# A change to a kernel

A Trainium2 kernel in Tile for eight cores. Each change is traced through the code before it is run; then its result is given, and at the end why.

## The inputs

From the reference program:

~~~python
kernel_name = 'mk_perceiver_d1_seqx_r4_670a15'
~~~

The reference program's inputs, by name, type and shape, before any split over the cores:

~~~text
x: bfloat16 [4, 256, 256]
ctx_1024: bfloat16 [4, 4096, 256]
L0_xattn_w1_w: bfloat16 [256, 256]
L0_xattn_w1_b: bfloat16 [256]
L0_xattn_w2_w: bfloat16 [256, 512]
L0_xattn_w2_b: bfloat16 [256]
L0_attn_q_w: bfloat16 [256, 256]
L0_attn_q_b: bfloat16 [256]
L0_attn_k_w: bfloat16 [256, 256]
L0_attn_k_b: bfloat16 [256]
L0_attn_v_w: bfloat16 [256, 256]
L0_attn_v_b: bfloat16 [256]
L0_attn_o_w: bfloat16 [256, 256]
L0_attn_o_b: bfloat16 [256]
L0_ffn_gate_w: bfloat16 [8, 256]
L0_ffn_wg: bfloat16 [8, 1024, 256]
L0_ffn_wu: bfloat16 [8, 1024, 256]
L0_ffn_wd: bfloat16 [8, 256, 1024]
~~~

## The kernel

This version passes the check below.

~~~python
import ml_dtypes
import numpy as np
from concourse import bass, mybir
from concourse.replica_groups import get_hbm_peer
BF = mybir.dt.bfloat16
F32 = mybir.dt.float32
I32 = mybir.dt.int32
ACTF = mybir.ActivationFunctionType
OP = mybir.AluOpType
AX = mybir.AxisListType
GROUPS = [list(range(8))]
NEG = -1.0e30
CAP = 64
def input_shard_spec():
    pair = ("core_a", "core_b")
    return {
        "x": (pair, None, None),
        "ctx_1024": (pair, "hbm", None),
    }
def kernel(tc, ins, outs):
    nc = tc.nc
    PE = nc.tensor
    V = nc.vector
    A = nc.scalar
    G = nc.gpsimd
    ident_np = np.eye(128, dtype=np.float32)
    tri_np = np.triu(np.ones((128, 128), np.float32), 1)
    iota_np = np.tile(np.arange(1, 129, dtype=np.float32)[None, :], (128, 1))
    parity = (np.arange(128) // 16) % 2
    par_np = np.stack([1 - parity, parity], axis=1).astype(np.float32)
    const_np = np.concatenate([ident_np, tri_np, iota_np, par_np], axis=1).astype(ml_dtypes.bfloat16)
    q = np.arange(128) % 64
    blk = np.arange(128) // 64
    k = np.arange(128)
    ok = (k[None, :] >= q[:, None]) & (k[None, :] <= q[:, None] + 64)
    first = ok & ((blk[:, None] == 1) | (k[None, :] >= 64))
    mask_np = np.where(np.stack([first, ok]), 0.0, NEG).astype(ml_dtypes.bfloat16)
    const_d = nc.inline_tensor(const_np, name="const_tab")
    mask_d = nc.inline_tensor(mask_np, name="mask_tab")
    with (
        tc.tile_pool(name="sb", bufs=1) as sb,
        tc.tile_pool(name="wk", bufs=2) as wk,
        tc.tile_pool(name="pS", bufs=2, space=bass.MemoryType.PSUM) as pS,
        tc.tile_pool(name="pT", bufs=4, space=bass.MemoryType.PSUM) as pT,
    ):
        def T(shape, dt, name):
            return sb.tile(shape, dt, name=name)
        def ps2(name="s"):
            return pS.tile([128, 1024], F32, name=name, tag="s")
        def ps(name="m"):
            return pT.tile([128, 512], F32, name=name, tag="t")
        def pt(name="t"):
            return pT.tile([128, 512], F32, name=name, tag="t")[:].bitcast(BF)
        A.preload_act_table_set("natural_log_exp_and_others")
        pid = nc.sync.partition_id()
        half = pid % 2
        cst = T([128, 386], BF, "cst")
        x_bf = T([128, 2, 256], BF, "x_bf")
        ctx = T([128, 16, 256], BF, "ctx")
        w1T = T([128, 2, 256], BF, "w1T")
        ctxT = T([128, 2, 2048], BF, "ctxT")
        w2T = T([128, 4, 256], BF, "w2T")
        wT = {nm: T([128, 2, 256], BF, "wT_" + nm) for nm in ("q", "k", "v", "o")}
        wgT = T([128, 2, 1024], BF, "wgT")
        wuT = T([128, 2, 1024], BF, "wuT")
        wdT = T([128, 8, 256], BF, "wdT")
        mask = T([128, 128], BF, "mask")
        wsrc = {nm: ins[f"L0_ffn_{nm}"] for nm in ("wg", "wu", "wd")}
        xin = ins["x"][0]
        csrc = ins["ctx_1024"][0]
        A.dma_start(out=cst[:], in_=const_d[:, :])
        nc.sync.dma_start(out=x_bf[:, 0, :], in_=xin[bass.ds(half * 128, 128), :])
        nc.sync.dma_start(out=x_bf[:, 1, :], in_=xin[bass.ds(128 - half * 128, 128), :])
        nc.sync.dma_start_transpose(out=w1T[:], in_=ins["L0_xattn_w1_w"][:, :])
        for i in range(4):
            nc.sync.dma_start_transpose(out=ctxT[:, :, 512 * i : 512 * i + 512], in_=csrc[512 * i : 512 * i + 512, :])
        cnat = csrc.rearrange("(n p) d -> p n d", p=128)
        for i in range(2):
            nc.sync.dma_start(out=ctx[:, 8 * i : 8 * i + 8, :], in_=cnat[:, 8 * i : 8 * i + 8, :])
        nc.sync.dma_start_transpose(out=w2T[:], in_=ins["L0_xattn_w2_w"][:, :])
        nc.sync.dma_start(out=mask[:], in_=mask_d[bass.ds(half, 1), :, :].rearrange("a p k -> (a p) k"))
        for nm in ("q", "k", "v", "o"):
            nc.sync.dma_start_transpose(out=wT[nm][:], in_=ins[f"L0_attn_{nm}_w"][:, :])
        for nm, dst in (("wg", wgT), ("wu", wuT), ("wd", wdT)):
            nc.sync.dma_start_transpose(out=dst[:], in_=wsrc[nm][bass.ds(pid, 1), :, :].rearrange("a r c -> (a r) c"))
        b1r = T([2, 128], BF, "b1r")
        G.dma_start(out=b1r[:], in_=ins["L0_xattn_w1_b"].rearrange("(n p) -> n p", p=128))
        def expert_view(nm, e):
            return wsrc[nm][bass.ds(e, 1), :, :].rearrange("a (n p) d -> p (a n) d", p=128)
        brow = T([6, 128], BF, "brow")
        b2r = T([1, 256], BF, "b2r")
        obr = T([1, 256], BF, "obr")
        gaten = T([8, 256], BF, "gaten")
        G.dma_start(out=b2r[:], in_=ins["L0_xattn_w2_b"].rearrange("(a n) -> a n", a=1))
        for r, nm in ((0, "v"), (2, "q"), (4, "k")):
            G.dma_start(out=brow[r : r + 2, :], in_=ins[f"L0_attn_{nm}_b"].rearrange("(n p) -> n p", p=128))
        G.dma_start(out=obr[:], in_=ins["L0_attn_o_b"].rearrange("(a n) -> a n", a=1))
        G.dma_start(out=gaten[:], in_=ins["L0_ffn_gate_w"][:, :])
        ident = cst[:, 0:128]
        tri = cst[:, 128:256]
        iota = cst[:, 256:384]
        ones = T([128, 128], BF, "ones")
        V.memset(ones[:], 1.0)
        one = ones[0:1, :]
        zero = T([128, 512], BF, "zero")
        V.memset(zero[:], 0.0)
        epsb = T([128, 1], F32, "epsb")
        V.memset(epsb[:], 1e-5)
        def tr(dst, src):
            PE.transpose(dst, src, ident[0 : src.shape[0], 0 : src.shape[0]])
        def warm(n, pool=ps):
            p = pool("warm")
            for _ in range(n):
                PE.matmul(p[:, 0:512], lhsT=zero[:, 0:128], rhs=zero[:], start=True, stop=True)
        def rstd(src, nm):
            st = wk.tile([128, 6], F32, name="st" + nm)
            mv = wk.tile([128, 2], F32, name="mv" + nm)
            rs = wk.tile([128, 1], F32, name="rs" + nm)
            V.bn_stats(out=st[:], in_=src)
            V.bn_aggr(out=mv[:], in_=st[:])
            A.activation(rs[:], mv[:, 1:2], ACTF.Ln, bias=epsb[:, 0:1])
            A.activation(rs[:], rs[:], ACTF.Exp, scale=-0.5)
            return mv, rs
        def layernorm(src, dst, nm):
            mv, rs = rstd(src, nm)
            V.tensor_scalar(dst, src, mv[:, 0:1], rs[:, 0:1], OP.subtract, OP.mult)
        h1 = T([128, 2, 256], BF, "h1")
        b1c = T([128, 2], F32, "b1c")
        h1T = T([128, 2, 256], BF, "h1T")
        bfT = T([128, 2, 256], BF, "bfT")
        negm = T([128, 2, 2], F32, "negm")
        ssum = T([128, 2, 2, 2], F32, "ssum")
        negM = T([128, 2], F32, "negM")
        av = T([128, 2, 2], F32, "av")
        cv = T([128, 2, 2], F32, "cv")
        stot = T([128, 2], F32, "stot")
        rtot = T([128, 2], F32, "rtot")
        lse = T([128, 2], F32, "lse")
        zA = T([128, 130], F32, "zA")
        zB = T([128, 128], F32, "zB")
        rA = T([128, 130], F32, "rA")
        rB = T([128, 128], F32, "rB")
        zs = {1: zA[:].bitcast(BF)[:, 0:256], 0: zB[:].bitcast(BF)}
        zr = {0: rA[:].bitcast(BF)[:, 0:256], 1: rB[:].bitcast(BF)}
        units = [(1, 0), (1, 1), (0, 0), (0, 1)]
        cps, sps, pr, ptp, prT, ozp, oTt, z0 = {}, {}, {}, {}, {}, {}, {}, {}
        def s_mm(u):
            t, kh = units[u]
            sps[u] = ps2()
            for c in range(2):
                for dc in range(2):
                    k0 = 1024 * kh + 512 * c
                    PE.matmul(sps[u][:, 512 * c : 512 * c + 512], lhsT=bfT[:, dc, t * 128 : t * 128 + 128], rhs=ctxT[:, dc, k0 : k0 + 512], start=dc == 0, stop=dc == 1)
        def s_max(u):
            t, kh = units[u]
            V.tensor_reduce(negm[:, t, kh : kh + 1], sps[u][:], AX.X, OP.max, negate=True)
        def s_exp(u, c):
            t, kh = units[u]
            if c == 0:
                pr[u] = wk.tile([128, 8, 128], BF, name="pr")
            A.activation(
                pr[u][:, 4 * c : 4 * c + 4, :].rearrange("p a b -> p (a b)"), sps[u][:, 512 * c : 512 * c + 512], ACTF.Exp,
                bias=negm[:, t, kh : kh + 1], accum_out=ssum[:, t, kh, c : c + 1],
            )
        def stats_max(t):
            V.tensor_tensor(negM[:, t : t + 1], negm[:, t, 0:1], negm[:, t, 1:2], OP.min)
            A.activation(av[:, t, :], negm[:, t, :], ACTF.Exp, bias=negM[:, t : t + 1], scale=-1.0)
        def stats_sum(t):
            V.tensor_mul(ssum[:, t], av[:, t, :].unsqueeze(2).to_broadcast([128, 2, 2]), ssum[:, t])
            V.tensor_reduce(stot[:, t : t + 1], ssum[:, t].rearrange("p a b -> p (a b)"), AX.X, OP.add)
        def stats_end(t):
            A.activation(lse[:, 1 - t : 2 - t], stot[:, t : t + 1], ACTF.Ln)
            V.reciprocal(rtot[:, t : t + 1], stot[:, t : t + 1])
            V.tensor_scalar_mul(cv[:, t, :], av[:, t, :], rtot[:, t : t + 1])
            V.tensor_sub(zA[:, 129 - t : 130 - t], lse[:, 1 - t : 2 - t], negM[:, t : t + 1])
        def pt_mm(u, c):
            if c == 0:
                ptp[u] = pt("pp")
                prT[u] = wk.tile([128, 8, 128], BF, name="prT")
            for j in range(4 * c, 4 * c + 4):
                tr(ptp[u][:, j * 128 : j * 128 + 128], pr[u][:, j, :])
        def pt_cp(u, c, op):
            op(prT[u][:, 4 * c : 4 * c + 4, :].rearrange("p a b -> p (a b)"), ptp[u][:, 512 * c : 512 * c + 512])
        def o_mm(u):
            t, kh = units[u]
            ozp[u] = ps("oz")
            for dc in range(2):
                for j in range(8):
                    PE.matmul(ozp[u][:, dc * 128 : dc * 128 + 128], lhsT=ctx[:, 8 * kh + j, dc * 128 : dc * 128 + 128], rhs=prT[u][:, j, :], start=j == 0, stop=j == 7)
            oTt[u] = wk.tile([128, 2, 128], BF, name="oT")
        def o_cp(u):
            A.copy(oTt[u][:].rearrange("p a b -> p (a b)"), ozp[u][:, 0:256])
        def z_mm(u):
            for dc in range(2):
                PE.matmul(ozp[u][:, 256:512], lhsT=oTt[u][:, dc, :], rhs=w2T[:, 2 + dc, :], start=dc == 0, stop=dc == 1)
        def z_out(u):
            t, kh = units[u]
            if kh == 0:
                z0[t] = wk.tile([128, 256], F32, name="z0")
                A.mul(z0[t][:], ozp[u][:, 256:512], cv[:, t, 0:1])
            else:
                V.scalar_tensor_tensor(zs[t], ozp[u][:, 256:512], cv[:, t, 1:2], z0[t][:], OP.mult, OP.add)
        def send(dst, src, stream):
            with tc.collective(replica_groups=GROUPS, shared_outs=[dst[:]], sems=1, stream=stream) as cc:
                (recv,) = cc.sems
                for arm in tc.SwitchCoreId(engines=[mybir.EngineType.Pool], n=128):
                    peer = get_hbm_peer(arm.pa)
                    cc.remote_dma(
                        dst[:], src[:], remote_sem=recv, pid=peer.peer_pid,
                        routing_id=peer.peer_routing_id, dma_engine_mask=peer.peer_dma_mask,
                    )
                cc.wait_inc(recv, 16, acquire=[dst[:]])
        gT = T([128, 2, 8], BF, "gT")
        pm = T([128, 2], F32, "pm")
        bcol = T([128, 6], F32, "bcol")
        bvb = T([128, 2], BF, "bvb")
        bqm = T([128, 2], F32, "bqm")
        obr2 = T([1, 256], BF, "obr2")
        cb = T([128, 2], F32, "cb")
        wp = T([128, 2], F32, "wp")
        wo = T([128, 2], F32, "wo")
        dg = T([128, 3, 128], BF, "dg")
        x1 = T([128, 2, 256], BF, "x1")
        h2 = T([128, 2, 256], BF, "h2")
        h2T = T([128, 2, 192], BF, "h2T")
        QT = T([128, 2, 2, 128], BF, "QT")
        KT = T([128, 2, 192], BF, "KT")
        Va = T([128, 2, 16, 32], BF, "Va")
        G.memset(Va[:], 1.0)
        nm4 = T([128, 4, 4], BF, "nm4")
        Pw = T([128, 4, 4, 128], BF, "Pw")
        PwT = T([128, 16, 128], BF, "PwT")
        rec = T([128, 16, 1], F32, "rec")
        att = T([128, 16, 16], BF, "att")
        attT = T([128, 2, 128], BF, "attT")
        x2 = T([128, 256], BF, "x2")
        x2T = T([128, 2, 128], BF, "x2T")
        h3 = T([128, 256], BF, "h3")
        top = T([128, 8], F32, "top")
        sel = T([128, 8], BF, "sel")
        pos = T([128, 8], F32, "pos")
        S0 = T([128, 8, CAP], BF, "S0")
        nv1 = T([128, 1], F32, "nv1")
        ew = T([128, 8], F32, "ew")
        den = T([128, 1], F32, "den")
        wgt = T([128, 8], F32, "wgt")
        wov = T([128, 8], F32, "wov")
        cntf = T([1, 1], F32, "cntf")
        cnti = T([1, 1], I32, "cnti")
        W0 = T([128, 4, 8, 16], BF, "W0")
        W0T = T([128, 4, 128], BF, "W0T")
        xs = T([128, 8, 2, CAP], BF, "xs")
        xe = T([128, 8, 2, CAP], BF, "xe")
        gsum = T([8, 1], F32, "gsum")
        gcen = T([8, 256], BF, "gcen")
        gscr = T([8, 256], BF, "gscr")
        def expert_part(k, raw, dst, ops, p=None, halves=(0, 1)):
            if p is None:
                p = pt("ep")
            src, out, m = raw[k // 2], dst[k // 2], k % 2
            for i in [4 * h + n for h in halves for n in range(4)]:
                if k < 4:
                    tr(p[:, i * 128 : i * 128 + 128], src[:, i, m * 128 : m * 128 + 128])
                else:
                    tr(p[:, i * 128 : i * 128 + 128], src[:, i % 2, (4 * m + i // 2) * 128 : (4 * m + i // 2) * 128 + 128])
            for h in halves:
                view = out[:, m, 512 * h : 512 * h + 512] if k < 4 else out[:, 4 * m + 2 * h : 4 * m + 2 * h + 2, :].rearrange("p a b -> p (a b)")
                ops[h](view, p[:, 512 * h : 512 * h + 512])
        basep = {}
        def make_base(t):
            basep[t] = ps("bs")
            PE.matmul(basep[t][:, 0:256], lhsT=one, rhs=b2r[:], start=True, stop=False)
            PE.matmul(basep[t][:, 0:256], lhsT=ident, rhs=x_bf[:, t, :], start=False, stop=False)
            for dc in range(2):
                PE.matmul(basep[t][:, 0:256], lhsT=h1T[:, dc, t * 128 : t * 128 + 128], rhs=w2T[:, dc, :], start=False, stop=False)
        DV, AC = V.tensor_copy, A.copy
        eng = mybir.EngineType
        with tc.manual_schedule(engines={eng.PE, eng.Activation, eng.DVE}):
            G.tensor_scalar(pm[:], cst[:, 384:386], 0.25, None, OP.mult)
            warm(6, ps2)
            ln = {t: rstd(x_bf[:, t, :], f"a{t}") for t in (1, 0)}
            for t in (1, 0):
                V.tensor_scalar(h1[:, t, :], x_bf[:, t, :], ln[t][0][:, 0:1], ln[t][1][:, 0:1], OP.subtract, OP.mult)
            hp, bp = {}, {}
            def bf_tr(t):
                hp[t] = pt("hp")
                for dc in range(2):
                    tr(hp[t][:, dc * 128 : dc * 128 + 128], h1[:, t, dc * 128 : dc * 128 + 128])
            def bf_cp(t):
                DV(h1T[:, :, t * 128 : t * 128 + 128], hp[t][:, 0:256].rearrange("p (a b) -> p a b", a=2))
            def bf_mm(t, p):
                bp[t] = p
                for kc in range(2):
                    for dc in range(2):
                        PE.matmul(p[:, kc * 128 : kc * 128 + 128], lhsT=w1T[:, dc, kc * 128 : kc * 128 + 128], rhs=h1T[:, dc, t * 128 : t * 128 + 128], start=dc == 0, stop=dc == 1)
            def bf_out(t):
                for kc in range(2):
                    V.tensor_scalar(bfT[:, kc, t * 128 : t * 128 + 128], bp[t][:, kc * 128 : kc * 128 + 128], b1c[:, kc : kc + 1], 1.0 / 16.0, OP.add, OP.mult)
            bf_tr(1)
            tr(hp[1][:, 512:514], b1r[:])
            bf_cp(1)
            DV(b1c[:], hp[1][:, 512:514])
            bf_mm(1, ps2("bp"))
            bf_tr(0)
            bf_out(1)
            s_mm(0)
            bf_cp(0)
            s_max(0)
            bf_mm(0, ps("bp"))
            s_mm(1)
            s_exp(0, 0)
            s_exp(0, 1)
            bf_out(0)
            s_max(1)
            pt_mm(0, 0)
            pt_mm(0, 1)
            pt_cp(0, 0, DV)
            pt_cp(0, 1, DV)
            s_exp(1, 0)
            s_mm(2)
            s_exp(1, 1)
            s_max(2)
            o_mm(0)
            stats_max(1)
            o_cp(0)
            pt_mm(1, 0)
            pt_mm(1, 1)
            pt_cp(1, 0, DV)
            pt_cp(1, 1, DV)
            s_mm(3)
            s_exp(2, 0)
            s_exp(2, 1)
            stats_sum(1)
            s_max(3)
            z_mm(0)
            o_mm(1)
            stats_end(1)
            o_cp(1)
            pt_mm(2, 0)
            pt_mm(2, 1)
            pt_cp(2, 0, DV)
            pt_cp(2, 1, DV)
            s_exp(3, 0)
            s_exp(3, 1)
            z_out(0)
            z_mm(1)
            stats_max(0)
            z_out(1)
            btp = pt()
            tr(btp[:, 0:6], brow[:])
            A.copy(bcol[:], btp[:, 0:6])
            A.copy(bvb[:], btp[:, 0:2])
            A.activation(gscr[:], gaten[:], ACTF.Copy, scale=-1.0 / 256.0, accum_out=gsum[:])
            G.tensor_scalar(gcen[:], gaten[:], gsum[:, 0:1], None, OP.add)
            o_mm(2)
            o_cp(2)
            pt_mm(3, 0)
            pt_mm(3, 1)
            pt_cp(3, 0, DV)
            stats_sum(0)
            pt_cp(3, 1, DV)
            stats_end(0)
            send(rA, zA, "pairA")
            z_mm(2)
            z_out(2)
            make_base(0)
            o_mm(3)
            V.tensor_scalar_mul(bqm[:], pm[:], bcol[:, 3:4])
            make_base(1)
            qwp = pt("gp")
            for dc in range(2):
                tr(qwp[:, dc * 8 : 8 + dc * 8], gcen[:, dc * 128 : dc * 128 + 128])
            for t in range(2):
                V.tensor_sub(cb[:, t : t + 1], zA[:, 129 - t : 130 - t], rA[:, 128 + t : 129 + t])
            V.tensor_scalar_min(cb[:], cb[:], 80.0)
            A.activation(cb[:], cb[:], ACTF.Exp)
            o_cp(3)
            A.copy(gT[:].rearrange("p a b -> p (a b)"), qwp[:, 0:16])
            V.tensor_scalar_add(wp[:], cb[:], 1.0)
            V.reciprocal(wp[:], wp[:])
            V.tensor_mul(wo[:], wp[:], cb[:])
            V.tensor_scalar_mul(dg[:, 0, :], ident, wp[:, 0:1])
            V.tensor_scalar_mul(dg[:, 1, :], ident, wo[:, 1:2])
            V.tensor_scalar_mul(dg[:, 2, :], ident, wp[:, 1:2])
            z_mm(3)
            PE.matmul(basep[0][:, 0:256], lhsT=dg[:, 0, :], rhs=zr[0], start=False, stop=True)
            PE.matmul(basep[1][:, 0:256], lhsT=dg[:, 1, :], rhs=zs[1], start=False, stop=False)
            z_out(3)
            send(rB, zB, "pairB")
            V.scalar_tensor_tensor(x1[:, 0, :], zs[0], wo[:, 0:1], basep[0][:, 0:256], OP.mult, OP.add)
            sw = [ps2("sw") for _ in range(2)]
            sb_ = [sw[j // 2][:, 512 * (j % 2) : 512 * (j % 2) + 512] for j in range(4)]
            for j in range(2):
                PE.matmul(sb_[j], lhsT=ident, rhs=mask[:].unsqueeze(1).to_broadcast([128, 4, 128]), start=True, stop=True)
            PE.matmul(basep[1][:, 0:256], lhsT=dg[:, 2, :], rhs=zr[1], start=False, stop=True)
            for j in range(2, 4):
                PE.matmul(sb_[j], lhsT=ident, rhs=mask[:].unsqueeze(1).to_broadcast([128, 4, 128]), start=True, stop=True)
            ln = {0: rstd(x1[:, 0, :], "b0"), 1: rstd(basep[1][:, 0:256], "b1")}
            V.tensor_scalar(h2[:, 0, :], x1[:, 0, :], ln[0][0][:, 0:1], ln[0][1][:, 0:1], OP.subtract, OP.mult)
            V.tensor_scalar(h2[:, 1, :], basep[1][:, 0:256], ln[1][0][:, 0:1], ln[1][1][:, 0:1], OP.subtract, OP.mult)
            hp = pt()
            for dc in range(2):
                tr(hp[:, dc * 128 : dc * 128 + 128], h2[:, 0, dc * 128 : dc * 128 + 128])
            V.tensor_copy(h2T[:, :, 64:192], hp[:, 0:256].rearrange("p (a b) -> p a b", a=2))
            hp = pt()
            for dc in range(2):
                tr(hp[:, dc * 128 : dc * 128 + 128], h2[:, 1, dc * 128 : dc * 128 + 128])
            V.tensor_copy(h2T[:, :, 0:64], hp[:, 0:256].rearrange("p (a b) -> p a b", a=2)[:, :, 64:128])
            qps = [ps("qp") for _ in range(2)]
            for c in range(2):
                for dc in range(2):
                    PE.matmul(qps[c][:, 0:128], lhsT=wT["q"][:, dc, c * 128 : c * 128 + 128], rhs=h2T[:, dc, 64:192], start=dc == 0, stop=dc == 1)
            kps = [ps("kp") for _ in range(2)]
            for c in range(2):
                for dc in range(2):
                    PE.matmul(kps[c][:, 0:192], lhsT=wT["k"][:, dc, c * 128 : c * 128 + 128], rhs=h2T[:, dc, :], start=dc == 0, stop=dc == 1)
            for e in range(2):
                V.tensor_scalar(QT[:, 0, e, :], qps[0][:, 0:128], bcol[:, 2:3], pm[:, e : e + 1], OP.add, OP.mult)
                A.activation(QT[:, 1, e, :], qps[1][:, 0:128], ACTF.Identity, bias=bqm[:, e : e + 1], scale=pm[:, e : e + 1])
            V.tensor_scalar_add(KT[:, 0, :], kps[0][:, 0:192], bcol[:, 4:5])
            A.activation(KT[:, 1, :], kps[1][:, 0:192], ACTF.Identity, bias=bcol[:, 5:6])
            for j in range(4):
                for c in range(2):
                    for e in range(2):
                        for sq in range(2):
                            PE.matmul(
                                sb_[j][sq * 64 : sq * 64 + 64, (2 * c + e) * 128 : (2 * c + e) * 128 + 128],
                                lhsT=QT[32 * j : 32 * j + 32, c, e, sq * 64 : sq * 64 + 64],
                                rhs=KT[32 * j : 32 * j + 32, c, sq * 64 : sq * 64 + 128],
                                start=False, stop=True, skip_group_check=True,
                            )
            vp = ps("vp")
            for sq in (1, 0):
                for dc in range(2):
                    PE.matmul(vp[:, sq * 256 : sq * 256 + 256], lhsT=h2T[:, dc, sq * 64 : sq * 64 + 128], rhs=wT["v"][:, dc, :], start=dc == 0, stop=dc == 1)
            for sq in range(2):
                A.copy(Va[:, sq, :, 0:16], vp[:, sq * 256 : sq * 256 + 256].rearrange("p (h d) -> p h d", d=16))
            wpt = {}
            def w_sub(j):
                PE.matmul(sb_[j], lhsT=ident, rhs=nm4[:, j, :].unsqueeze(2).to_broadcast([128, 4, 128]), start=False, stop=True, skip_group_check=True)
            def w_exp(j):
                A.activation(Pw[:, j].rearrange("p a b -> p (a b)"), sb_[j], ACTF.Exp)
            def w_tr(j, op):
                p = pt("wpt")
                for g in range(4):
                    tr(p[:, g * 128 : g * 128 + 128], Pw[:, j, g, :])
                op(PwT[:, 4 * j : 4 * j + 4, :].rearrange("p a b -> p (a b)"), p[:, 0:512])
            def w_pv(j):
                for g in range(4):
                    hd = 8 * (g // 2) + 2 * j + g % 2
                    for sq in range(2):
                        PE.matmul(po[sq * 64 : sq * 64 + 64, hd, 0:17], lhsT=PwT[:, 4 * j + g, sq * 64 : sq * 64 + 64], rhs=Va[:, sq, hd, 0:17], start=True, stop=True)
            for j in range(4):
                V.tensor_reduce(nm4[:, j, :], sb_[j].rearrange("p (g n) -> p g n", g=4), AX.X, OP.max, negate=True)
            w_sub(0)
            w_sub(1)
            obp = ps("obp")
            for dc in range(2):
                PE.matmul(obp[0:1, 0:256], lhsT=bvb[:, dc : dc + 1], rhs=wT["o"][:, dc, :], start=dc == 0, stop=dc == 1)
            w_exp(0)
            w_exp(1)
            w_sub(2)
            w_sub(3)
            V.tensor_add(obr2[:], obp[0:1, 0:256], obr[:])
            w_tr(0, V.tensor_copy)
            w_exp(2)
            w_exp(3)
            w_tr(1, V.tensor_copy)
            po = ps("pw")[:].rearrange("p (h d) -> p h d", d=32)
            w_pv(0)
            w_tr(2, V.tensor_copy)
            w_pv(1)
            w_tr(3, V.tensor_copy)
            w_pv(2)
            w_pv(3)
            warm(1)
            V.reciprocal(rec[:], po[:, :, 16:17])
            V.tensor_mul(att[:], po[:, :, 0:16], rec[:].to_broadcast([128, 16, 16]))
            px = ps("px")
            PE.matmul(px[:, 0:256], lhsT=ident, rhs=x1[:, 0, :], start=True, stop=False)
            PE.matmul(px[:, 0:256], lhsT=one, rhs=obr2[:], start=False, stop=False)
            ap_ = pt()
            for dc in range(2):
                tr(ap_[:, dc * 128 : dc * 128 + 128], att[:].rearrange("p h d -> p (h d)")[:, dc * 128 : dc * 128 + 128])
            V.tensor_copy(attT[:].rearrange("p a b -> p (a b)"), ap_[:, 0:256])
            for dc in range(2):
                PE.matmul(px[:, 0:256], lhsT=attT[:, dc, :], rhs=wT["o"][:, dc, :], start=False, stop=dc == 1)
            A.copy(x2[:], px[:, 0:256])
            ln3 = rstd(px[:, 0:256], "c")
            xp = pt()
            for dc in range(2):
                tr(xp[:, dc * 128 : dc * 128 + 128], x2[:, dc * 128 : dc * 128 + 128])
            V.tensor_copy(x2T[:].rearrange("p a b -> p (a b)"), xp[:, 0:256])
            pl = ps("pl")
            warm(1)
            for dc in range(2):
                PE.matmul(pl[:, 0:8], lhsT=x2T[:, dc, :], rhs=gT[:, dc, :], start=dc == 0, stop=dc == 1)
            warm(2)
            V.max(out=top[:], in_=pl[:, 0:8])
            V.tensor_scalar(sel[:], pl[:, 0:8], top[:, 1:2], None, OP.is_ge)
            V.tensor_scalar(h3[:], x2[:], ln3[0][:, 0:1], ln3[1][:, 0:1], OP.subtract, OP.mult)
            pc = ps("pc")
            PE.matmul(pc[:, 0:8], lhsT=tri, rhs=sel[:], start=True, stop=True)
            warm(2)
            V.scalar_tensor_tensor(pos[:], pc[:, 0:8], 1.0, sel[:], OP.add, OP.mult)
            dp = [ps("dp") for _ in range(2)]
            for hh in range(2):
                V.tensor_tensor(
                    S0[:, 4 * hh : 4 * hh + 4, :], iota[:, 0:CAP].unsqueeze(1).to_broadcast([128, 4, CAP]),
                    pos[:, 4 * hh : 4 * hh + 4].unsqueeze(2).to_broadcast([128, 4, CAP]), OP.is_equal,
                )
                for hc in range(2):
                    PE.matmul(dp[hc][:, 256 * hh : 256 * hh + 256], lhsT=h3[:, hc * 128 : hc * 128 + 128], rhs=S0[:, 4 * hh : 4 * hh + 4, :].rearrange("p e s -> p (e s)"), start=True, stop=True)
            V.tensor_copy(xs[:, :, 0, :], dp[0][:].rearrange("p (e s) -> p e s", e=8))
            A.copy(xs[:, :, 1, :], dp[1][:].rearrange("p (e s) -> p e s", e=8))
            PE.matmul(pc[0:1, 16:24], lhsT=ones[:, 0:1], rhs=sel[:], start=True, stop=True)
            warm(1)
            V.tensor_scalar(nv1[:], top[:, 0:1], ln3[1][:, 0:1], -1.0, OP.mult, OP.mult)
            A.activation(ew[:], pl[:, 0:8], ACTF.Exp, bias=nv1[:, 0:1], scale=ln3[1][:, 0:1])
            V.tensor_reduce(cntf[:], pc[0:1, 16:24], AX.X, OP.max)
            V.tensor_copy(cnti[:], cntf[:])
            V.tensor_mul(wgt[:], ew[:], sel[:])
            V.tensor_reduce(den[:], wgt[:], AX.X, OP.add)
            V.reciprocal(den[:], den[:])
            V.tensor_scalar_mul(wgt[:], wgt[:], den[:, 0:1])
            V.tensor_scalar(wov[:], pos[:], float(CAP), None, OP.is_gt)
            V.tensor_mul(wov[:], wov[:], wgt[:])
            V.tensor_mul(
                W0[:].rearrange("p c e s -> p e c s"), S0[:].rearrange("p e (c s) -> p e c s", s=16),
                wgt[:].unsqueeze(2).unsqueeze(3).to_broadcast([128, 8, 4, 16]),
            )
            A.preload_act_table_set("silu_and_others")
            warm(1)
        with tc.collective(replica_groups=GROUPS, shared_outs=[xe[:]], sems=1, stream="disp") as cc:
            (recv,) = cc.sems
            inc = cc.remote_dma_broadcast_einops(
                xe[:].rearrange("p r c s -> p r (c s)"), xs[:].rearrange("p e c s -> p e (c s)"),
                remote_sem=recv, rearrange="R p S f -> S p R f",
            )
            cc.wait_inc(recv, inc, acquire=[xe[:]])
        hid = T([128, 8, 512], BF, "hid")
        with tc.manual_schedule(engines={eng.PE, eng.Activation, eng.DVE}):
            for ic in range(8):
                if ic % 2 == 0:
                    pp = ps2("gu")
                    pg, pu = pp[:, 0:512], pp[:, 512:1024]
                else:
                    pg, pu = ps("g")[:], ps("u")[:]
                for w, dst in ((wgT, pg), (wuT, pu)):
                    for hc in range(2):
                        PE.matmul(dst, lhsT=w[:, hc, ic * 128 : ic * 128 + 128], rhs=xe[:, :, hc, :].rearrange("p r (c s) -> p c r s", s=16), start=hc == 0, stop=hc == 1)
                sg = wk.tile([128, 512], BF, name="sg")
                A.activation(sg[:], pg, ACTF.Silu)
                V.tensor_mul(hid[:, ic, :], sg[:], pu)
                if ic == 3:
                    wtp = pt()
                    for c in range(4):
                        tr(wtp[:, c * 128 : c * 128 + 128], W0[:, c].rearrange("p e s -> p (e s)"))
                    A.copy(W0T[:].rearrange("p a b -> p (a b)"), wtp[:, 0:512])
        ys = T([128, 4, 256], BF, "ys")
        ye = T([128, 4, 256], BF, "ye")
        for c in range(4):
            p = ps()
            for ic in range(8):
                PE.matmul(p[:, 0:256], lhsT=hid[:, ic, 128 * c : 128 * c + 128], rhs=wdT[:, ic, :], start=ic == 0, stop=ic == 7)
            (V.tensor_copy if c % 2 == 0 else A.copy)(ys[:, c, :], p[:, 0:256])
        for k in range(2):
            part = ye[:, 2 * k : 2 * k + 2, :]
            with tc.collective(replica_groups=GROUPS, shared_outs=[part], sems=1, stream=f"ret{k}") as cc:
                (recv,) = cc.sems
                inc = cc.remote_dma_broadcast_einops(part, ys[:, 2 * k : 2 * k + 2, :], remote_sem=recv, rearrange="R (S p) c f -> S (R p) c f")
                cc.wait_inc(recv, inc, acquire=[part])
        cnt = nc.values_load(cnti[0:1, 0:1], engines=[eng.PE, eng.Activation, eng.DVE, eng.SP, eng.Pool], min_val=0, max_val=128)
        with tc.If(cnt > CAP):
            h3T2 = T([128, 2, 128], BF, "h3T2")
            acc = T([128, 256], F32, "acc")
            V.tensor_copy(acc[:], x2[:])
            p = pt()
            for dc in range(2):
                tr(p[:, dc * 128 : dc * 128 + 128], h3[:, dc * 128 : dc * 128 + 128])
            V.tensor_copy(h3T2[:].rearrange("p a b -> p (a b)"), p[:, 0:256])
            with tc.For_i(0, 8, 1) as e:
                raw = {}
                for nm, shape in (("wg", [128, 8, 256]), ("wu", [128, 8, 256]), ("wd", [128, 2, 1024])):
                    raw[nm] = wk.tile(shape, BF, name="raw_" + nm)
                    nc.sync.dma_start(out=raw[nm][:], in_=expert_view(nm, e))
                gt = wk.tile([128, 2, 1024], BF, name="ov_g")
                ut = wk.tile([128, 2, 1024], BF, name="ov_u")
                dt_ = wk.tile([128, 8, 256], BF, name="ov_d")
                for k in range(6):
                    expert_part(k, (raw["wg"], raw["wu"], raw["wd"]), (gt, ut, dt_), (V.tensor_copy, A.copy))
                hd_ = wk.tile([128, 8, 128], BF, name="ov_h")
                for ic in range(8):
                    pg, pu = ps("g"), ps("u")
                    for w, dst in ((gt, pg), (ut, pu)):
                        for hc in range(2):
                            PE.matmul(dst[:, 0:128], lhsT=w[:, hc, ic * 128 : ic * 128 + 128], rhs=h3T2[:, hc, :], start=hc == 0, stop=hc == 1)
                    sg = wk.tile([128, 128], BF, name="ov_s")
                    A.activation(sg[:], pg[:, 0:128], ACTF.Silu)
                    V.tensor_mul(hd_[:, ic, :], sg[:], pu[:, 0:128])
                p = ps()
                for ic in range(8):
                    PE.matmul(p[:, 0:256], lhsT=hd_[:, ic, :], rhs=dt_[:, ic, :], start=ic == 0, stop=ic == 7)
                V.scalar_tensor_tensor(acc[:], p[:, 0:256], wov[:, bass.ds(e, 1)], acc[:], OP.mult, OP.add)
            V.tensor_copy(x2[:], acc[:])
        p = ps()
        for c in range(4):
            PE.matmul(p[:, 0:256], lhsT=W0T[:, c, :], rhs=ye[:, c, :], start=c == 0, stop=c == 3)
        fin = T([128, 256], BF, "fin")
        V.tensor_add(fin[:], p[:, 0:256], x2[:])
        allr = T([128, 8, 256], BF, "allr")
        osrc = outs[0][:, :, :].flatten().rearrange("(r p f) -> p r f", r=8, p=128)
        for k, (a, b) in enumerate(((0, 64), (64, 96), (96, 128))):
            part = allr[a:b]
            with tc.collective(replica_groups=GROUPS, shared_outs=[part], sems=1, stream=f"gath{k}") as cc:
                (recv,) = cc.sems
                inc = cc.remote_dma_broadcast_einops(part, fin[a:b, :], remote_sem=recv, repeat="R p f -> S p R f")
                cc.wait_inc(recv, inc, acquire=[part])
            (A if k == 1 else nc.sync).dma_start(out=osrc[a:b], in_=part)
~~~

## The check

Each version is built for the chip and then run in the instruction-level simulator with its race detector on. The run must end, and the outputs must be finite and agree with the reference within bounds. A version can fail by a data race, a semaphore race, a deadlock, NaN or inf, wrong values, a read of memory that it has not written, or a refusal by the build. The simulator fills memory that was never written with NaN and refuses most reads of bytes that still belong to an earlier tile. Tile gives a tile its slot at its first write; tiles of one tag take their slots in the order in which the code first writes them, while other ready work may be reordered; a deadlock over slots is found when the kernel is built. The race detector takes semaphore waits and drains, with what follows from them, as order. Queue order serves between TensorE's matmuls and transposes, except in the row-tile case below; on another engine it does not order a compute instruction's write after an earlier compute instruction's read, whatever the distance. It also counts as data races, when nothing orders them, two engines on one PSUM bank and 32-partition quadrant, reads included; two matmuls from different row tiles of one tiling mode into one bank and quadrant; and two Pool instructions in which different Q7 cores both read or both write the same 16 partitions, the cores being counted from each operand's start partition. A wait on an engine's compute instruction covers its earlier compute instructions. Most reads of SBUF or PSUM bytes last written under another tensor's name are refused, padding included.

## Change 1, to the kernel above

~~~diff
--- before.py
+++ after.py
@@ -40,20 +40,25 @@
     with (
         tc.tile_pool(name="sb", bufs=1) as sb,
         tc.tile_pool(name="wk", bufs=2) as wk,
-        tc.tile_pool(name="pS", bufs=2, space=bass.MemoryType.PSUM) as pS,
-        tc.tile_pool(name="pT", bufs=4, space=bass.MemoryType.PSUM) as pT,
+        tc.tile_pool(name="pT", bufs=1, space=bass.MemoryType.PSUM) as pT,
     ):
         def T(shape, dt, name):
             return sb.tile(shape, dt, name=name)
+        ring = {"lo": 0, "hi": 2}
+        def bank(i, name):
+            return pT.tile([128, 512], F32, name=name, tag=f"b{i}")
         def ps2(name="s"):
-            return pS.tile([128, 1024], F32, name=name, tag="s")
+            ring["lo"] = (ring["lo"] + 1) % 4
+            return bank((ring["lo"] + 3) % 4, name)
         def ps(name="m"):
-            return pT.tile([128, 512], F32, name=name, tag="t")
+            ring["hi"] = (ring["hi"] + 1) % 4
+            return bank(4 + (ring["hi"] + 3) % 4, name)
         def pt(name="t"):
-            return pT.tile([128, 512], F32, name=name, tag="t")[:].bitcast(BF)
+            return ps(name)[:].bitcast(BF)
         A.preload_act_table_set("natural_log_exp_and_others")
-        pid = nc.sync.partition_id()
-        half = pid % 2
+        wgT = T([128, 2, 1024], BF, "wgT")
+        wuT = T([128, 2, 1024], BF, "wuT")
+        wdT = T([128, 8, 256], BF, "wdT")
         cst = T([128, 386], BF, "cst")
         x_bf = T([128, 2, 256], BF, "x_bf")
         ctx = T([128, 16, 256], BF, "ctx")
@@ -61,32 +66,36 @@
         ctxT = T([128, 2, 2048], BF, "ctxT")
         w2T = T([128, 4, 256], BF, "w2T")
         wT = {nm: T([128, 2, 256], BF, "wT_" + nm) for nm in ("q", "k", "v", "o")}
-        wgT = T([128, 2, 1024], BF, "wgT")
-        wuT = T([128, 2, 1024], BF, "wuT")
-        wdT = T([128, 8, 256], BF, "wdT")
         mask = T([128, 128], BF, "mask")
+        wgn = T([128, 8, 256], BF, "wgn")
+        wun = T([128, 8, 256], BF, "wun")
+        wdn = T([128, 2, 1024], BF, "wdn")
         wsrc = {nm: ins[f"L0_ffn_{nm}"] for nm in ("wg", "wu", "wd")}
         xin = ins["x"][0]
         csrc = ins["ctx_1024"][0]
-        A.dma_start(out=cst[:], in_=const_d[:, :])
-        nc.sync.dma_start(out=x_bf[:, 0, :], in_=xin[bass.ds(half * 128, 128), :])
-        nc.sync.dma_start(out=x_bf[:, 1, :], in_=xin[bass.ds(128 - half * 128, 128), :])
+        cnat = csrc.rearrange("(n p) d -> p n d", p=128)
+        def expert_view(nm, e):
+            return wsrc[nm][bass.ds(e, 1), :, :].rearrange("a (n p) d -> p (a n) d", p=128)
         nc.sync.dma_start_transpose(out=w1T[:], in_=ins["L0_xattn_w1_w"][:, :])
-        for i in range(4):
-            nc.sync.dma_start_transpose(out=ctxT[:, :, 512 * i : 512 * i + 512], in_=csrc[512 * i : 512 * i + 512, :])
-        cnat = csrc.rearrange("(n p) d -> p n d", p=128)
+        apid = A.partition_id()
+        ahalf = apid % 2
+        A.dma_start(out=x_bf[:, 1, :], in_=xin[bass.ds(128 - ahalf * 128, 128), :])
+        A.dma_start(out=x_bf[:, 0, :], in_=xin[bass.ds(ahalf * 128, 128), :])
+        G.dma_start(out=cst[:], in_=const_d[:, :])
         for i in range(2):
-            nc.sync.dma_start(out=ctx[:, 8 * i : 8 * i + 8, :], in_=cnat[:, 8 * i : 8 * i + 8, :])
+            nc.sync.dma_start_transpose(out=ctxT[:, :, 1024 * i : 1024 * i + 1024], in_=csrc[1024 * i : 1024 * i + 1024, :])
+        for i in range(2):
+            A.dma_start(out=ctx[:, 8 * i : 8 * i + 8, :], in_=cnat[:, 8 * i : 8 * i + 8, :])
         nc.sync.dma_start_transpose(out=w2T[:], in_=ins["L0_xattn_w2_w"][:, :])
-        nc.sync.dma_start(out=mask[:], in_=mask_d[bass.ds(half, 1), :, :].rearrange("a p k -> (a p) k"))
         for nm in ("q", "k", "v", "o"):
             nc.sync.dma_start_transpose(out=wT[nm][:], in_=ins[f"L0_attn_{nm}_w"][:, :])
-        for nm, dst in (("wg", wgT), ("wu", wuT), ("wd", wdT)):
-            nc.sync.dma_start_transpose(out=dst[:], in_=wsrc[nm][bass.ds(pid, 1), :, :].rearrange("a r c -> (a r) c"))
+        pid = nc.sync.partition_id()
+        half = pid % 2
+        nc.sync.dma_start(out=mask[:], in_=mask_d[bass.ds(half, 1), :, :].rearrange("a p k -> (a p) k"))
+        for nm, dst in (("wg", wgn), ("wu", wun), ("wd", wdn)):
+            nc.sync.dma_start(out=dst[:], in_=expert_view(nm, pid))
         b1r = T([2, 128], BF, "b1r")
         G.dma_start(out=b1r[:], in_=ins["L0_xattn_w1_b"].rearrange("(n p) -> n p", p=128))
-        def expert_view(nm, e):
-            return wsrc[nm][bass.ds(e, 1), :, :].rearrange("a (n p) d -> p (a n) d", p=128)
         brow = T([6, 128], BF, "brow")
         b2r = T([1, 256], BF, "b2r")
         obr = T([1, 256], BF, "obr")
@@ -146,20 +155,22 @@
         cps, sps, pr, ptp, prT, ozp, oTt, z0 = {}, {}, {}, {}, {}, {}, {}, {}
         def s_mm(u):
             t, kh = units[u]
-            sps[u] = ps2()
             for c in range(2):
+                sps[u, c] = bank(2 * (u % 2) + c, "s")
                 for dc in range(2):
                     k0 = 1024 * kh + 512 * c
-                    PE.matmul(sps[u][:, 512 * c : 512 * c + 512], lhsT=bfT[:, dc, t * 128 : t * 128 + 128], rhs=ctxT[:, dc, k0 : k0 + 512], start=dc == 0, stop=dc == 1)
+                    PE.matmul(sps[u, c][:], lhsT=bfT[:, dc, t * 128 : t * 128 + 128], rhs=ctxT[:, dc, k0 : k0 + 512], start=dc == 0, stop=dc == 1)
         def s_max(u):
             t, kh = units[u]
-            V.tensor_reduce(negm[:, t, kh : kh + 1], sps[u][:], AX.X, OP.max, negate=True)
+            cm = [wk.tile([128, 1], F32, name=f"cm{c}") for c in range(2)]
+            for c in range(2):
+                V.tensor_reduce(cm[c][:], sps[u, c][:], AX.X, OP.max, negate=True)
+            V.tensor_tensor(negm[:, t, kh : kh + 1], cm[0][:], cm[1][:], OP.min)
         def s_exp(u, c):
             t, kh = units[u]
-            if c == 0:
-                pr[u] = wk.tile([128, 8, 128], BF, name="pr")
+            pr[u, c] = wk.tile([128, 4, 128], BF, name=f"pr{c}")
             A.activation(
-                pr[u][:, 4 * c : 4 * c + 4, :].rearrange("p a b -> p (a b)"), sps[u][:, 512 * c : 512 * c + 512], ACTF.Exp,
+                pr[u, c][:].rearrange("p a b -> p (a b)"), sps[u, c][:], ACTF.Exp,
                 bias=negm[:, t, kh : kh + 1], accum_out=ssum[:, t, kh, c : c + 1],
             )
         def stats_max(t):
@@ -174,19 +185,18 @@
             V.tensor_scalar_mul(cv[:, t, :], av[:, t, :], rtot[:, t : t + 1])
             V.tensor_sub(zA[:, 129 - t : 130 - t], lse[:, 1 - t : 2 - t], negM[:, t : t + 1])
         def pt_mm(u, c):
-            if c == 0:
-                ptp[u] = pt("pp")
-                prT[u] = wk.tile([128, 8, 128], BF, name="prT")
-            for j in range(4 * c, 4 * c + 4):
-                tr(ptp[u][:, j * 128 : j * 128 + 128], pr[u][:, j, :])
+            ptp[u, c] = bank(4 + c, "pp")[:].bitcast(BF)
+            for j in range(4):
+                tr(ptp[u, c][:, j * 128 : j * 128 + 128], pr[u, c][:, j, :])
         def pt_cp(u, c, op):
-            op(prT[u][:, 4 * c : 4 * c + 4, :].rearrange("p a b -> p (a b)"), ptp[u][:, 512 * c : 512 * c + 512])
+            prT[u, c] = wk.tile([128, 4, 128], BF, name=f"prT{c}")
+            op(prT[u, c][:].rearrange("p a b -> p (a b)"), ptp[u, c][:, 0:512])
         def o_mm(u):
             t, kh = units[u]
-            ozp[u] = ps("oz")
+            ozp[u] = bank(6 + u % 2, "oz")
             for dc in range(2):
                 for j in range(8):
-                    PE.matmul(ozp[u][:, dc * 128 : dc * 128 + 128], lhsT=ctx[:, 8 * kh + j, dc * 128 : dc * 128 + 128], rhs=prT[u][:, j, :], start=j == 0, stop=j == 7)
+                    PE.matmul(ozp[u][:, dc * 128 : dc * 128 + 128], lhsT=ctx[:, 8 * kh + j, dc * 128 : dc * 128 + 128], rhs=prT[u, j // 4][:, j % 4, :], start=j == 0, stop=j == 7)
             oTt[u] = wk.tile([128, 2, 128], BF, name="oT")
         def o_cp(u):
             A.copy(oTt[u][:].rearrange("p a b -> p (a b)"), ozp[u][:, 0:256])
@@ -227,7 +237,7 @@
         KT = T([128, 2, 192], BF, "KT")
         Va = T([128, 2, 16, 32], BF, "Va")
         G.memset(Va[:], 1.0)
-        nm4 = T([128, 4, 4], BF, "nm4")
+        nm4 = [T([128, 4], BF, f"nm4_{j}") for j in range(4)]
         Pw = T([128, 4, 4, 128], BF, "Pw")
         PwT = T([128, 16, 128], BF, "PwT")
         rec = T([128, 16, 1], F32, "rec")
@@ -251,9 +261,18 @@
         W0T = T([128, 4, 128], BF, "W0T")
         xs = T([128, 8, 2, CAP], BF, "xs")
         xe = T([128, 8, 2, CAP], BF, "xe")
+        ye = T([128, 4, 256], BF, "ye")
+        allr = T([128, 8, 256], BF, "allr")
         gsum = T([8, 1], F32, "gsum")
         gcen = T([8, 256], BF, "gcen")
         gscr = T([8, 256], BF, "gscr")
+        def expert_piece(k, ops=None):
+            expert_part(k, (wgn, wun, wdn), (wgT, wuT, wdT), ops or (A.copy, A.copy))
+        eps = {}
+        def expert_half(k, h):
+            if h == 0:
+                eps[k] = ps2("eh")[:].bitcast(BF)
+            expert_part(k, (wgn, wun, wdn), (wgT, wuT, wdT), (A.copy, A.copy), eps[k], (h,))
         def expert_part(k, raw, dst, ops, p=None, halves=(0, 1)):
             if p is None:
                 p = pt("ep")
@@ -268,7 +287,7 @@
                 ops[h](view, p[:, 512 * h : 512 * h + 512])
         basep = {}
         def make_base(t):
-            basep[t] = ps("bs")
+            basep[t] = bank(4 + t, "bs")
             PE.matmul(basep[t][:, 0:256], lhsT=one, rhs=b2r[:], start=True, stop=False)
             PE.matmul(basep[t][:, 0:256], lhsT=ident, rhs=x_bf[:, t, :], start=False, stop=False)
             for dc in range(2):
@@ -277,22 +296,22 @@
         eng = mybir.EngineType
         with tc.manual_schedule(engines={eng.PE, eng.Activation, eng.DVE}):
             G.tensor_scalar(pm[:], cst[:, 384:386], 0.25, None, OP.mult)
-            warm(6, ps2)
+            warm(8, ps2)
             ln = {t: rstd(x_bf[:, t, :], f"a{t}") for t in (1, 0)}
             for t in (1, 0):
                 V.tensor_scalar(h1[:, t, :], x_bf[:, t, :], ln[t][0][:, 0:1], ln[t][1][:, 0:1], OP.subtract, OP.mult)
             hp, bp = {}, {}
             def bf_tr(t):
-                hp[t] = pt("hp")
+                hp[t] = bank(7 - t, "hp")[:].bitcast(BF)
                 for dc in range(2):
                     tr(hp[t][:, dc * 128 : dc * 128 + 128], h1[:, t, dc * 128 : dc * 128 + 128])
             def bf_cp(t):
                 DV(h1T[:, :, t * 128 : t * 128 + 128], hp[t][:, 0:256].rearrange("p (a b) -> p a b", a=2))
-            def bf_mm(t, p):
-                bp[t] = p
+            def bf_mm(t):
+                bp[t] = bank(5 - t, "bp")
                 for kc in range(2):
                     for dc in range(2):
-                        PE.matmul(p[:, kc * 128 : kc * 128 + 128], lhsT=w1T[:, dc, kc * 128 : kc * 128 + 128], rhs=h1T[:, dc, t * 128 : t * 128 + 128], start=dc == 0, stop=dc == 1)
+                        PE.matmul(bp[t][:, kc * 128 : kc * 128 + 128], lhsT=w1T[:, dc, kc * 128 : kc * 128 + 128], rhs=h1T[:, dc, t * 128 : t * 128 + 128], start=dc == 0, stop=dc == 1)
             def bf_out(t):
                 for kc in range(2):
                     V.tensor_scalar(bfT[:, kc, t * 128 : t * 128 + 128], bp[t][:, kc * 128 : kc * 128 + 128], b1c[:, kc : kc + 1], 1.0 / 16.0, OP.add, OP.mult)
@@ -300,25 +319,25 @@
             tr(hp[1][:, 512:514], b1r[:])
             bf_cp(1)
             DV(b1c[:], hp[1][:, 512:514])
-            bf_mm(1, ps2("bp"))
+            bf_mm(1)
             bf_tr(0)
             bf_out(1)
+            bf_cp(0)
             s_mm(0)
-            bf_cp(0)
             s_max(0)
-            bf_mm(0, ps("bp"))
+            bf_mm(0)
+            bf_out(0)
             s_mm(1)
             s_exp(0, 0)
             s_exp(0, 1)
-            bf_out(0)
             s_max(1)
             pt_mm(0, 0)
             pt_mm(0, 1)
             pt_cp(0, 0, DV)
             pt_cp(0, 1, DV)
             s_exp(1, 0)
+            s_exp(1, 1)
             s_mm(2)
-            s_exp(1, 1)
             s_max(2)
             o_mm(0)
             stats_max(1)
@@ -332,6 +351,8 @@
             s_exp(2, 1)
             stats_sum(1)
             s_max(3)
+            for buf in (rA[0:1, 0:1], rB[0:1, 0:1], xe[0:1, 0, 0, 0:1], ye[0:1, 0, 0:1], ye[0:1, 2, 0:1], allr[0:1, 0, 0:1], allr[64:65, 0, 0:1], allr[96:97, 0, 0:1]):
+                G.tensor_copy(buf, negm[0:1, 0, 1:2])
             z_mm(0)
             o_mm(1)
             stats_end(1)
@@ -346,7 +367,7 @@
             z_mm(1)
             stats_max(0)
             z_out(1)
-            btp = pt()
+            btp = bank(0, "bt")[:].bitcast(BF)
             tr(btp[:, 0:6], brow[:])
             A.copy(bcol[:], btp[:, 0:6])
             A.copy(bvb[:], btp[:, 0:2])
@@ -363,11 +384,11 @@
             send(rA, zA, "pairA")
             z_mm(2)
             z_out(2)
-            make_base(0)
             o_mm(3)
             V.tensor_scalar_mul(bqm[:], pm[:], bcol[:, 3:4])
+            make_base(0)
             make_base(1)
-            qwp = pt("gp")
+            qwp = bank(1, "gp")[:].bitcast(BF)
             for dc in range(2):
                 tr(qwp[:, dc * 8 : 8 + dc * 8], gcen[:, dc * 128 : dc * 128 + 128])
             for t in range(2):
@@ -388,8 +409,7 @@
             z_out(3)
             send(rB, zB, "pairB")
             V.scalar_tensor_tensor(x1[:, 0, :], zs[0], wo[:, 0:1], basep[0][:, 0:256], OP.mult, OP.add)
-            sw = [ps2("sw") for _ in range(2)]
-            sb_ = [sw[j // 2][:, 512 * (j % 2) : 512 * (j % 2) + 512] for j in range(4)]
+            sb_ = [ps2("sw")[:] for _ in range(4)]
             for j in range(2):
                 PE.matmul(sb_[j], lhsT=ident, rhs=mask[:].unsqueeze(1).to_broadcast([128, 4, 128]), start=True, stop=True)
             PE.matmul(basep[1][:, 0:256], lhsT=dg[:, 2, :], rhs=zr[1], start=False, stop=True)
@@ -419,6 +439,7 @@
                 A.activation(QT[:, 1, e, :], qps[1][:, 0:128], ACTF.Identity, bias=bqm[:, e : e + 1], scale=pm[:, e : e + 1])
             V.tensor_scalar_add(KT[:, 0, :], kps[0][:, 0:192], bcol[:, 4:5])
             A.activation(KT[:, 1, :], kps[1][:, 0:192], ACTF.Identity, bias=bcol[:, 5:6])
+            expert_piece(0, (V.tensor_copy, V.tensor_copy))
             for j in range(4):
                 for c in range(2):
                     for e in range(2):
@@ -437,7 +458,7 @@
                 A.copy(Va[:, sq, :, 0:16], vp[:, sq * 256 : sq * 256 + 256].rearrange("p (h d) -> p h d", d=16))
             wpt = {}
             def w_sub(j):
-                PE.matmul(sb_[j], lhsT=ident, rhs=nm4[:, j, :].unsqueeze(2).to_broadcast([128, 4, 128]), start=False, stop=True, skip_group_check=True)
+                PE.matmul(sb_[j], lhsT=ident, rhs=nm4[j][:].unsqueeze(2).to_broadcast([128, 4, 128]), start=False, stop=True, skip_group_check=True)
             def w_exp(j):
                 A.activation(Pw[:, j].rearrange("p a b -> p (a b)"), sb_[j], ACTF.Exp)
             def w_tr(j, op):
@@ -451,7 +472,7 @@
                     for sq in range(2):
                         PE.matmul(po[sq * 64 : sq * 64 + 64, hd, 0:17], lhsT=PwT[:, 4 * j + g, sq * 64 : sq * 64 + 64], rhs=Va[:, sq, hd, 0:17], start=True, stop=True)
             for j in range(4):
-                V.tensor_reduce(nm4[:, j, :], sb_[j].rearrange("p (g n) -> p g n", g=4), AX.X, OP.max, negate=True)
+                V.tensor_reduce(nm4[j][:], sb_[j].rearrange("p (g n) -> p g n", g=4), AX.X, OP.max, negate=True)
             w_sub(0)
             w_sub(1)
             obp = ps("obp")
@@ -466,6 +487,7 @@
             w_exp(2)
             w_exp(3)
             w_tr(1, V.tensor_copy)
+            expert_piece(1)
             po = ps("pw")[:].rearrange("p (h d) -> p h d", d=32)
             w_pv(0)
             w_tr(2, V.tensor_copy)
@@ -473,6 +495,7 @@
             w_tr(3, V.tensor_copy)
             w_pv(2)
             w_pv(3)
+            expert_piece(2)
             warm(1)
             V.reciprocal(rec[:], po[:, :, 16:17])
             V.tensor_mul(att[:], po[:, :, 0:16], rec[:].to_broadcast([128, 16, 16]))
@@ -483,19 +506,23 @@
             for dc in range(2):
                 tr(ap_[:, dc * 128 : dc * 128 + 128], att[:].rearrange("p h d -> p (h d)")[:, dc * 128 : dc * 128 + 128])
             V.tensor_copy(attT[:].rearrange("p a b -> p (a b)"), ap_[:, 0:256])
+            expert_half(3, 0)
             for dc in range(2):
                 PE.matmul(px[:, 0:256], lhsT=attT[:, dc, :], rhs=wT["o"][:, dc, :], start=False, stop=dc == 1)
             A.copy(x2[:], px[:, 0:256])
+            expert_half(3, 1)
             ln3 = rstd(px[:, 0:256], "c")
             xp = pt()
             for dc in range(2):
                 tr(xp[:, dc * 128 : dc * 128 + 128], x2[:, dc * 128 : dc * 128 + 128])
+            expert_half(4, 0)
             V.tensor_copy(x2T[:].rearrange("p a b -> p (a b)"), xp[:, 0:256])
             pl = ps("pl")
             warm(1)
             for dc in range(2):
                 PE.matmul(pl[:, 0:8], lhsT=x2T[:, dc, :], rhs=gT[:, dc, :], start=dc == 0, stop=dc == 1)
             warm(2)
+            expert_half(4, 1)
             V.max(out=top[:], in_=pl[:, 0:8])
             V.tensor_scalar(sel[:], pl[:, 0:8], top[:, 1:2], None, OP.is_ge)
             V.tensor_scalar(h3[:], x2[:], ln3[0][:, 0:1], ln3[1][:, 0:1], OP.subtract, OP.mult)
@@ -530,6 +557,7 @@
                 wgt[:].unsqueeze(2).unsqueeze(3).to_broadcast([128, 8, 4, 16]),
             )
             A.preload_act_table_set("silu_and_others")
+            expert_piece(5, (V.tensor_copy, V.tensor_copy))
             warm(1)
         with tc.collective(replica_groups=GROUPS, shared_outs=[xe[:]], sems=1, stream="disp") as cc:
             (recv,) = cc.sems
@@ -541,11 +569,7 @@
         hid = T([128, 8, 512], BF, "hid")
         with tc.manual_schedule(engines={eng.PE, eng.Activation, eng.DVE}):
             for ic in range(8):
-                if ic % 2 == 0:
-                    pp = ps2("gu")
-                    pg, pu = pp[:, 0:512], pp[:, 512:1024]
-                else:
-                    pg, pu = ps("g")[:], ps("u")[:]
+                pg, pu = (ps2("g")[:], ps2("u")[:]) if ic % 2 == 0 else (ps("g")[:], ps("u")[:])
                 for w, dst in ((wgT, pg), (wuT, pu)):
                     for hc in range(2):
                         PE.matmul(dst, lhsT=w[:, hc, ic * 128 : ic * 128 + 128], rhs=xe[:, :, hc, :].rearrange("p r (c s) -> p c r s", s=16), start=hc == 0, stop=hc == 1)
@@ -558,7 +582,6 @@
                         tr(wtp[:, c * 128 : c * 128 + 128], W0[:, c].rearrange("p e s -> p (e s)"))
                     A.copy(W0T[:].rearrange("p a b -> p (a b)"), wtp[:, 0:512])
         ys = T([128, 4, 256], BF, "ys")
-        ye = T([128, 4, 256], BF, "ye")
         for c in range(4):
             p = ps()
             for ic in range(8):
@@ -608,7 +631,6 @@
             PE.matmul(p[:, 0:256], lhsT=W0T[:, c, :], rhs=ye[:, c, :], start=c == 0, stop=c == 3)
         fin = T([128, 256], BF, "fin")
         V.tensor_add(fin[:], p[:, 0:256], x2[:])
-        allr = T([128, 8, 256], BF, "allr")
         osrc = outs[0][:, :, :].flatten().rearrange("(r p f) -> p r f", r=8, p=128)
         for k, (a, b) in enumerate(((0, 64), (64, 96), (96, 128))):
             part = allr[a:b]
~~~

### Trace

**1. The diff, hunk by hunk.**
- Pools: `pS` is removed. `pT` has `bufs=1` and tags `b0`..`b7`, one bank each. `ps2` rotates over b0-b3, `ps`/`pt` over b4-b7 with `"hi": 2`.
- Loads: x moves to the ACT queue and cst to Pool, ctxT takes two transposes, and the mask comes later. Expert weights land plain in `wgn/wun/wdn`.
- Attention: `sps`, `pr`, `ptp`, `prT` split per `(u, c)`; `cm0/cm1` are new; banks are fixed.
- `nm4` becomes four tiles. `ye` and `allr` move up.
- `expert_piece/expert_half` transpose on PE. `make_base`, `bf_*`, `btp`, `qwp` get fixed banks.
- Order changes: `bf_cp(0)`, `bf_out(0)`, `s_exp(1, 1)`, `make_base(0)`; Pool pre-writes of the receive buffers.
- `sb_` is four `ps2` tiles. Expert pieces are inserted, and the gate/up banks come from `ps2`/`ps`.

**2. Loads and expert weights.** Who writes `wgT` before the hidden loop? `expert_piece(0)`, `(1)`, `(2)`, `expert_half(3,·)`, `(4,·)` and `expert_piece(5)` cover k = 0..5. For k=0, `tr(p[:, i*128..], src[:, i, 0:128])` runs for i=0..7 and the two copies fill `out[:, 0, 0:512]` and `[512:1024]`. For k=4, i=0 and 1 give `wdT[:, 0, 0:256]`, and i=7 gives row 3, second half. k=5 fills rows 4..7. The layout equals the removed transposes. Each operand is a bf16 view of one 2 KiB bank, 1024 elements, so the last index fits. The two `ctxT` transposes cover 0..2047. The copies out of PSUM are on ACT and DVE, which may read it.

**3. Fixed banks in the first attention.** Does any tile meet a live predecessor?
- b0: warm, `sps[0,0]`, `sps[2,0]`, btp. `s_exp(0,0)` precedes `s_mm(2)`, and `s_exp(2,0)` precedes btp.
- b2/b3: `sps[1]` is read by both `s_exp(1,·)` calls before `s_mm(3)`.
- b4/b5: `bp[1]`/`bp[0]` are read by `bf_out` before `pt_mm(0,·)`; each `pt_cp(u)` precedes `pt_mm(u+1)`; `make_base` comes after `pt_cp(3,1)`.
- b6: `hp[1]`, `ozp[0]`, `ozp[2]`. `z_out(0)` precedes `o_mm(2)`.
- b7: `hp[0]`, `ozp[1]`, `ozp[3]`. `z_out(1)` precedes `o_mm(3)`.
- b1: `sps[2,1]`, then qwp, after `s_exp(2,1)`.
All of these follow the code order, so they close.

**4. SBUF work tiles.** `pr0` with two buffers: u=2 needs u=0 freed, and `pt_mm(0, 0)` stands before `s_exp(2,0)`. `prT0` for u=2 needs `o_mm(0)`, which stands before `pt_cp(2,0)`. The max of both halves becomes `OP.min` of two negated maxima, which is right. The growth is about 12 KiB for the natural weights, with no large total visible.

**5. The lo ring.** warm(8) takes b0. `sb_` takes b1, b2, b3, b0, after qwp, `sps[3]` and btp have been read. `eps[3]` takes b1 and `eps[4]` takes b2, both after `w_exp`. Gate/up starts at b3, b0, then b1, b2. These close.

**6. The hi ring, counted.** Each call takes the next of 6, 7, 4, 5:
1 hp b6, 2 hp b7, 3 and 4 qps b4/b5, 5 and 6 kps b6/b7, 7 ep0 b4, 8 vp b5, 9 obp b6, 10 `w_tr(0)` b7, 11 `w_tr(1)` b4, 12 ep1 b5, 13 po b6, 14 `w_tr(2)` b7, 15 `w_tr(3)` b4, 16 ep2 b5, 17 warm b6, 18 px b7, 19 ap_ b4, 20 xp b5, 21 pl b6, 22 warm b7, 23 warm b4, 24 pc b5, 25 warm b6, 26 and 27 dp b7/b4, 28 warm b5, 29 ep5 b6, 30 warm b7.

**7. Call 17 against po.** The warm in b6 is written before `V.reciprocal(rec[:], po...)` in the code. Can PE waiting there block that read? rec and att need only `w_pv(0..3)`, which precede the warm on PE. DVE reaches them, po is released, and PE goes on. It costs time and makes no cycle.

**8. Call 25 against pl.** pl (b6) is written by the two `PE.matmul(pl[:, 0:8]...)`. Its readers are `V.max`, the `sel` comparison and, much later, `A.activation(ew[:], pl[:, 0:8], ACTF.Exp, bias=nv1...)`. Call 25 is the `warm(2)` directly after `PE.matmul(pc[:, 0:8], lhsT=tri...)`, with one slot for its tag. Its first matmul must therefore wait until ew has run.

Can ew run? It needs nv1. In the code, DVE runs `pos`, `S0` for both halves, then `V.tensor_copy(xs[:, :, 0, :], dp[0]...)`, and only then nv1. On ACT, `A.copy(xs[:, :, 1, :], dp[1]...)` stands before ew. Both copies need the dp matmuls, and PE has those after the warm.

The ring is PE warm 25 → ew → nv1 → xs copies → dp matmuls → PE warm 25. The block is `tc.manual_schedule(engines={eng.PE, eng.Activation, eng.DVE})`, which keeps each of these three queues in written order, so neither nv1 nor the dp matmuls can move forward. Before the change, four interchangeable slots let this warm take one that an earlier warm had freed while pl stayed live. The starting value of `hi` changes nothing, because the distance 25 − 21 is four.

**9. Remaining places.** Call 28 shares b5 with pc. Its last reader cntf needs the count matmul and, in DVE's written order, the dp matmuls, all issued before that warm, so there is no cycle. ep5 in b6 follows warm 25. The Pool pre-writes read `negm[0:1, 0, 1:2]`, written by `s_max(3)` just before, and they touch SBUF only. `allr` and `ye` are written by them before the collectives.

**10. Weighing.** The slot cycle at the `warm(2)` after pc is certain once the three engines keep written order, and it appears while the kernel is built, ahead of any simulated run. The remaining uncertainty is how strictly the manual schedule holds, since its definition is not printed. Steps 2 to 5 and 9 yield no other fault. The forecast is a deadlock over bank b6.

Verdict before the run: it deadlocks (chance of passing: 17 in 100).

### Result

The version deadlocked.

~~~text
concourse.bass_interp.DeadlockException: Deadlock detected!
Tile warm_1063 (needed by I-1064, InstMatmult from kernel.py::123) is waiting for a slot of tag 'b6' of pool 'pT' (bufs=1); all of that tag's slots are held by pl_1045.
If the tiles on a line above must be live at the same time, raise bufs= for their tag or give some of them another tag.
Core 0, ins I-1065, InstMatmult from kernel.py::123 deadlocked waiting for instruction I-1064, InstMatmult from kernel.py::123 to start in instruction I-1065
Core 0, ins I-1070, InstMatmult from kernel.py::540 deadlocked waiting for instruction I-1065, InstMatmult from kernel.py::123 to start in instruction I-1070
Core 0, ins I-1071, InstMatmult from kernel.py::540 deadlocked waiting for instruction I-1070, InstMatmult from kernel.py::540 to start in instruction I-1071
Core 0, ins I-1073, InstMatmult from kernel.py::540 deadlocked waiting for instruction I-1071, InstMatmult from kernel.py::540 to start in instruction I-1073
Core 0, ins I-1075, InstTensorCopy from kernel.py::541 deadlocked waiting for instruction I-1070, InstMatmult from kernel.py::540 to complete in instruction I-1075
Core 0, ins I-1075, InstTensorCopy from kernel.py::541 deadlocked waiting for instruction I-1073, InstMatmult from kernel.py::540 to complete in instruction I-1075
Core 0, ins I-1076, InstTensorCopy from kernel.py::542 deadlocked waiting for instruction I-1074, InstMatmult from /
~~~

## Trying a fix

Step 8 found this fault. Tile `warm_1063`, needed by I-1064, is its call 25, and `pl_1045`, which holds the only slot of `b6`, is call 21. I-1070, the first listed matmul at line 540, is a `dp` matmul, and I-1075 at 541 is the `xs` copy that waits for it.

~~~diff
--- before.py
+++ after.py
@@ -518,5 +518,5 @@
             expert_half(4, 0)
             V.tensor_copy(x2T[:].rearrange("p a b -> p (a b)"), xp[:, 0:256])
-            pl = ps("pl")
+            pl = ps2("pl")
             warm(1)
             for dc in range(2):
~~~

`pl` takes b3 after `w_exp(2)` has read it, and gate/up then runs b0, b1, b2, b3. Later hi calls shift by one: `pc` b4, warm b5, `dp` b6/b7, the next warm b4 behind `cntf`, which needs no later PE work. No cycle remains in the count. The likeliest hidden fault is a Pool race: the pre-writes of `allr` at partitions 64 and 96 use the first core, while `pm` and `Va` use others. Chance of passing: 74 in 100.

The patched version passed the check.

The run confirms that moving `pl` to the lo ring cures the deadlock; the patched version was not run on a chip. The Pool race that the forecast feared over `allr` was not reported. No wait is added by hand, and the pre-writes and expert pieces stay. The patch gives up only the written bank order: `pl` takes a turn in b0 to b3 and shifts later banks of both rings. By the same count `bank(3, "pl")` would serve at that line, but it was not run.

## Why change 1 failed

The check states the rule: a tile gets its slot at its first write, and tiles of one tag are first written in code order. With `bufs=1` that write must wait for the last read of the tile before. The earlier kernel had the same lines, but the four slots of tag `"t"` were interchangeable, so this warm could take one that an earlier warm had freed.

On a chip. The build stops while the instructions are being ordered, so no program exists and nothing reaches a chip.

The trace in hindsight. The forecast of a deadlock over b6 was right. Steps 6 and 8 decided it, and both hold: the thirty calls recount as step 6 gives them, and the message names the tag and the two tiles that step 8 predicts. The result also settles the doubt in step 10 about how strictly the manual schedule holds, since the printed chain shows PE held at the warm with the dp matmuls behind it. Step 7's harmless wait of a warm on po is not contradicted. The trace named no second fault, and the patched version passed without one.

To carry over. When interchangeable PSUM slots become a fixed rotation of single-slot tags, count every call, scratch warm-ups included, from each long-lived tile to the next user of its bank. Then check that the tile's last reader does not depend on that user or on work queued behind it.
